# Selective state-space mixer with gating, output projection and routed low-rank update

A Trainium2 kernel in raw Bass, and a series of changes to it. Each change is traced through the code, then its result is given.

`tokens_part` fills `h_all`, `mixer_part` runs layer norm, a convolution, a selective scan and gating for B = 4 batches, and `output_part` projects the result and adds a routed low-rank update. In the mixer each batch has DC = 16 slots of N = 16 steps. Per step the scalar engine makes `decay`, GpSimd or the vector engine makes `drive`, the vector engine scans and multiplies by `c_bc`, and the tensor engine sums `prod` into `y_ps`. The rings `decay`, `drive` and `prod` hold four, two and three entries. The engines are ordered by explicit semaphores: in the mixer and the output part each counter is pre-raised by CREDIT, `done(count)` adds the same CREDIT to every target, and DMA semaphores move by 16.

## The inputs

The reference program's inputs, by name, type and shape:

~~~text
x: float32 [4, 128, 64, 2]
txt: float32 [4, 512, 1024]
L0_tok_log_dt: float32 [128]
L0_tok_B: float32 [128, 64, 2]
L0_tok_inv_A_real: float32 [128, 64]
L0_tok_A_imag: float32 [128, 64]
L0_attn_W_in: float32 [4096, 1024]
L0_attn_conv_w: float32 [2048, 4]
L0_attn_conv_b: float32 [2048]
L0_attn_Wx: float32 [96, 2048]
L0_attn_dt_ln_w: float32 [64]
L0_attn_b_ln_w: float32 [16]
L0_attn_c_ln_w: float32 [16]
L0_attn_Wdt: float32 [2048, 64]
L0_attn_dt_bias: float32 [2048]
L0_attn_A: float32 [2048, 16]
L0_attn_D_param: float32 [2048]
L0_attn_W_out: float32 [1024, 2048]
L0_ffn_A_w: float32 [512, 1024]
L0_ffn_B_w: float32 [1024, 512]
L0_ffn_Wq_w: float32 [16, 1024]
L0_ffn_keys: float32 [64, 16]
~~~

## The kernel

This version passes the check below. Parts that the changes do not touch are left out, as marked.

~~~python
import numpy as np
from contextlib import ExitStack
import concourse.bass as bass
from concourse import mybir
P = 128
F32 = mybir.dt.float32
F32R = mybir.dt.float32r
ALU = mybir.AluOpType
ACT = mybir.ActivationFunctionType
AX = mybir.AxisListType.X
B = 4
HS, NS = 128, 64
L = 1024
KC = L // P
TOK = 640
TT = TOK // P
HALF = TOK // 2
D = 2048
DC = D // P
N = 16
R = 64
RBC = R + 2 * N
TAPS = 4
E = 64
RANK = 8
RD = 16
BN = E * RANK
MC = BN // P
NA, NB1, NB2 = 16, 8, 8
NV = NA + NB1 + NB2
TWO_PI_HI = 6.28125
TWO_PI_MID = 0.0019350051879882812
TWO_PI_LO = 2 * np.pi - TWO_PI_HI - TWO_PI_MID
ROUND = 1.5 * 2.0 ** 23
PI_MAX = 3.1415925
LN_EPS = 1e-5
RMS_EPS = 1e-6
def tokens_part(nc, a, sem):
    with ExitStack() as ctx:
        sb = lambda name, shape: ctx.enter_context(nc.sbuf_tensor(name, shape, F32))
# ... lines 41 to 56 left out
        ps = [ctx.enter_context(nc.psum_tensor(f"t_ps{g}", [P, 8, 64], F32)) for g in range(8)]
# ... lines 58 to 67 left out
        def _(sp):
            n = 0
            for half in range(2):
                rows = slice(64 * half, 64 * half + 64)
                for dst, src in ((aim, a["aimT"]), (iar, a["iarT"]), (br, a["brT"]), (bi, a["biT"])):
                    sp.dma_start(dst[rows, :], src).then_inc(ld, 16)
                sp.dma_start(cr[rows, :, :], a["crT"]).then_inc(ld, 16)
                sp.dma_start(ci[rows, :, :], a["ciT"]).then_inc(ld, 16)
                n += 6
            sp.dma_start(ldt[:, :], a["log_dt"].partition_broadcast(P)).then_inc(ld, 16)
            sp.dma_start(cst[:, :], a["cst"]).then_inc(ld, 16)
            assert n + 2 == 14
            sp.wait_ge(ev, 8)
            for hh in range(2):
                for c in range(B):
                    p0 = 64 * hh + NA * c
                    dst = a["h_all"][c, 64 * hh:64 * hh + 64, :].rearrange("h (a b) -> a h b", a=NA)
                    sp.dma_start(dst, kout[p0:p0 + NA, :, :]).then_inc(st, 16)
            for c in range(B):
                sp.dma_start(a["h_all"][c, P:TOK, :], a["txt"][c]).then_inc(st, 16)
            sp.wait_ge(st, 16 * 12)
        count = [0]
# ... lines 90 to 92 left out
        def _(act):
            act.wait_ge(ld, 16 * 14)
            act.activation(small["dt"][:], ldt[:], ACT.Exp).then_inc(ac, 1)
            act.activation(small["are"][:], iar[:], ACT.Exp).then_inc(ac, 1)
            act.wait_ge(dv, marks_mag)
            act.activation(mag[:], mag[:], ACT.Exp).then_inc(ac, 1)
            for x, (t, m) in enumerate(((own, marks_arg[0]), (swp, marks_arg[1]))):
                act.wait_ge(dv, m)
                act.activation(t[:], t[:], ACT.Sin).then_inc(ac, 1)
# ... lines 102 to 187 left out
        def _(pe):
            pe.wait_ge(dv, marks["w"])
            for g in range(8):
                for x in range(8):
                    for hh in range(2):
                        h = 64 * hh + 8 * g + x
                        last = pe.matmul(ps[g][64 * hh:64 * hh + 64, x, :], w[:, h, :], e2[:, h, :],
                                         start=True, stop=True)
                last.then_inc(mm, 1)
CREDIT = 8
DMA = 16
RING_A, RING_U, RING_C = 4, 2, 3
SHARE = 4
def done(count):
    return count + CREDIT
def stored(count):
    return DMA * count + DMA
def over_chunks(eng, body):
    with eng.Fori(0, DC // 2 - 1) as c2:
        for place in range(2):
            body(2 * c2 + place, place, c2, False)
    for place in range(2):
        body(DC - 2 + place, place, DC // 2 - 1, place == 1)
def newton_step(dve, v, r, t, eps, counter, at):
    dve.scalar_tensor_tensor(out=t, in0=v, scalar=eps, in1=r, op0=ALU.add, op1=ALU.mult).then_inc(counter, 1)
    dve.wait_ge(counter, done(at + 1))
    dve.tensor_tensor(t, t, r, ALU.mult).then_inc(counter, 1)
    dve.wait_ge(counter, done(at + 2))
    dve.tensor_scalar(t, t, -0.5, 1.5, ALU.mult, ALU.add).then_inc(counter, 1)
    dve.wait_ge(counter, done(at + 3))
    dve.tensor_tensor(r, r, t, ALU.mult).then_inc(counter, 1)
    dve.wait_ge(counter, done(at + 4))
def row(t, i):
    return t[bass.ds(i, 1)].squeeze(0)
def mixer_part(nc, a, sem):
    with ExitStack() as ctx:
        sb = lambda name, shape: ctx.enter_context(nc.sbuf_tensor(name, shape, F32))
# ... lines 225 to 255 left out
        ssm_t = sb("ssm_t", [P, 3, TT])
        inv_count = sb("inv_count", [P, 3, TT])
        consts = sb("consts", [P, 3])
        zero = sb("zero", [1, P])
        bank_pair = lambda name: ctx.enter_context(nc.psum_tensor(name, [P, 2, 512], F32))
        y_ps, g0, state_ps = bank_pair("y_ps"), bank_pair("g0"), bank_pair("state_ps")
        STATES = 3
        states = state_ps[:].rearrange("p x t -> p (x t)")[:, 0:STATES * HALF].rearrange("p (s t) -> p s t", t=HALF)
        g1 = ctx.enter_context(nc.psum_tensor("g1", [P, 512], F32))
        ssm_ps = ctx.enter_context(nc.psum_tensor("ssm_ps", [P, 512], F32))
        h_first = b_bc[:].rearrange("p n t -> p (n t)")
        xn_out = decay[:].rearrange("p a t -> p (a t)")
        cst_ld, ht_ld, bc_st = sem("cst_ld"), pair("ht_ld"), sem("bc_st")
        h0_ld = [sem(f"h0_ld{t}") for t in range(TT)]
        xn_st, xn_ld = pair("xn_st"), sem("xn_ld")
        wu_ld, wg_ld, wdt_ld, uy_ld = pair("wu_ld"), pair("wg_ld"), pair("wdt_ld"), pair("uy_ld")
        bc_ld = [sem(f"bc_ld{g}") for g in range(4)]
        u_st, y_st = sem("u_st"), sem("y_st")
        names = ("setup ln_bn ln_stat ln_root ln_newton ln_xn ln_tr ln_cp u_mm u_raw u_tap u_conv u_sig u_act wx_mm "
# ... lines 275 to 280 left out
        with nc.Block() as credits:
            @credits.gpsimd
            def _(pool):
                for s in counters:
                    pool.sem_inc(s, CREDIT)
                for s in (u_st, y_st, *xn_st):
                    pool.sem_inc(s, DMA)
# ... lines 288 to 291 left out
        RMS_STEPS = 14
        first_banks = (g0, y_ps)
        def h_at(k, place):
            return h_first[:, L * k:L * k + L] if place is None else h_t[:, place]
        def over_first(eng, body):
# ... lines 297 to 301 left out
        def pool_drives(i, n):
            return (N - N // SHARE) * i + n + 1 - (n + 1) // SHARE
        def own_drives(i, n):
            return N // SHARE * i + (n + 1) // SHARE
        @block.sync
        def _(sp):
            for dst, src in ((w_x[:], a["w_x"]), (a_par[:], a["A"]), (conv_w[:], a["conv_w"]),
                             (conv_b, a["conv_b"]), (dt_bias, a["dt_bias"]), (d_par, a["D"]),
                             (ident[:], a["ident"])):
                sp.dma_start(dst, src).then_inc(cst_ld, DMA)
            for x, name in enumerate(("dt_ln", "b_ln", "c_ln")):
                lo, hi = (0, R, R + N, RBC)[x:x + 2]
                sp.dma_start(ln_w[:, lo:hi], a[name].partition_broadcast(P)).then_inc(cst_ld, DMA)
            def load_wu(c, place, j):
                sp.wait_ge(u_mm, done(j - 1))
                sp.dma_start(w_u[:, place], row(a["w_u"], c)).then_inc(wu_ld[place], DMA)
            def load_slot(c, place, i):
                sp.wait_ge(dl_mm, done(i - 1))
                sp.dma_start(w_dt[:, place], row(a["w_dt"], c)).then_inc(wdt_ld[place], DMA)
                sp.wait_ge(g_mm, done(2 * i - 2))
                sp.dma_start(w_g[:, place], row(a["w_g"], c)).then_inc(wg_ld[place], DMA)
                sp.wait_ge(y_st, stored(i - 1))
                sp.dma_start(u_y[:, place], row(a["u_scr"], i)).then_inc(uy_ld[place], DMA)
            def store_u(j):
                sp.wait_ge(u_act, done(j + 1))
                sp.dma_start(row(a["u_scr"], j), u_new[:]).then_inc(u_st, DMA)
            def store_y(b, c, place, i):
                sp.wait_ge(y_ok, done(i + 1))
                dst = a["y_scr"][TT * b:TT * b + TT, :, bass.ds(c, 1), :].squeeze(2).rearrange("t p k -> p t k")
                sp.dma_start(dst, u_y[:, place].rearrange("p (t k) -> p t k", t=TT)).then_inc(y_st, DMA)
            def broadcast_bc(b):
                sp.wait_ge(ssm_cp, done(2 * (b + 1)))
                sp.dma_start(a["bc_scr"][b], ssmT[R:RBC, :]).then_inc(bc_st, DMA)
                sp.wait_ge(bc_st, DMA * (b + 1))
                for g in range(4):
                    lo, hi = 4 * g, 4 * g + 4
                    k = N * (DC * b - 1) + hi
                    if b:
                        sp.wait_ge(drive_ok, done(pool_drives(DC * b - 1, hi - 1)))
                        sp.wait_ge(prod_ok, done(2 * k))
                    sp.dma_start(b_bc[:, lo:hi, :], a["bc_scr"][b, lo:hi, :].partition_broadcast(P)).then_inc(bc_ld[g], DMA)
                    sp.dma_start(c_bc[:, lo:hi, :],
                                 a["bc_scr"][b, N + lo:N + hi, :].partition_broadcast(P)).then_inc(bc_ld[g], DMA)
            def load_xn(b):
                for t in range(TT):
                    sp.dma_start(xnT[:, b % 2, :, P * t:P * t + P], a["xn_scr"][TT * b + t]).then_inc(xn_ld, DMA)
            for t in range(TT):
                sp.dma_start(h_at(t, None), row(a["h_rows"], t)).then_inc(h0_ld[t], DMA)
            load_wu(0, 0, 0)
            load_wu(1, 1, 1)
            with sp.Fori(0, DC // 2 - 1) as c2:
                for place in range(2):
                    c = 2 * c2 + place
                    load_wu(c + 2, place, c + 2)
                    store_u(c)
            for c in range(DC - 2, DC):
# ... lines 358 to 365 left out
            for b in range(B):
                ahead = b + 1 < B
                def slot(c, place, c2, last, b=b, ahead=ahead):
                    i = c + DC * b
                    if not last:
                        load_slot(c + 1, 1 - place, i + 1)
                        if ahead:
                            load_wu(c + 1, 1 - place, i + DC + 1)
                    if ahead:
                        store_u(i + DC)
                    if ahead and last:
                        sp.wait_ge(u_st, stored(DC * (b + 2)))
                        load_slot(0, 0, DC * (b + 1))
                        if b + 2 < B:
                            load_wu(0, 0, DC * (b + 2))
                            sp.wait_ge(g_mm, done(2 * DC * (b + 1)))
                            load_xn(b + 2)
                        broadcast_bc(b + 1)
                    store_y(b, c, place, i)
                over_chunks(sp, slot)
            sp.wait_ge(y_st, stored(DC * B))
        @block.scalar
        def _(act):
            def load_h(k, place):
                act.dma_start(h_t[:, place], row(a["h_rows"], k)).then_inc(ht_ld[place], DMA)
            def root(k):
                act.wait_ge(ln_stat, done(k + 1))
                act.activation(mv[:, 3:4], mv[:, 1:2], ACT.Ln, bias=consts[:, 0:1]).then_inc(ln_root, 1)
                act.wait_ge(ln_root, done(2 * k + 1))
                act.activation(mv[:, 2:3], mv[:, 3:4], ACT.Exp, scale=-0.5).then_inc(ln_root, 1)
            def norm_out(k, place, uses):
                act.wait_ge(ln_tr, done(k + 1))
                act.wait_ge(xn_st[place], stored(uses))
                act.copy(xn_out[:, L * place:L * place + L].rearrange("p (x k) -> p x k", x=2), state_ps[:]).then_inc(ln_cp, 1)
                act.wait_ge(ln_cp, done(k + 1))
                act.dma_start(row(a["xn_scr"], k), xn_out[:, L * place:L * place + L].rearrange("p (k t) -> p k t", t=P)
                              ).then_inc(xn_st[place], DMA)
            def u_out(c, j, bank):
# ... lines 404 to 408 left out
                act.activation(v2(u_new[:]), hv(bank), ACT.Identity, bias=conv_b[:, bass.ds(c, 1)],
                               scale=conv_w[:, bass.ds(c * TAPS + TAPS - 1, 1)]).then_inc(u_tap, 1)
            def sigmoid(t, x, counter, at):
                act.activation(t, x, ACT.Exp, scale=-1.0).then_inc(counter, 1)
                act.wait_ge(counter, done(at + 1))
                act.activation(t, t, ACT.Ln, bias=consts[:, 2:3]).then_inc(counter, 1)
                act.wait_ge(counter, done(at + 2))
                act.activation(t, t, ACT.Exp, scale=-1.0).then_inc(counter, 1)
            def u_sigmoid(j):
                act.wait_ge(u_conv, done(3 * j + 3))
                sigmoid(raw[:, TAPS - 1:], u_new[:], u_sig, 3 * j)
            def softplus(step, c, place, i, y_used):
                bias = dt_bias[:, bass.ds(c, 1)]
                if step == 0:
                    act.wait_ge(dl_mm, done(i + 1))
                    act.wait_ge(du_ok, done(i - 1))
                    act.wait_ge(dl_add, done(i))
                    act.wait_ge(y_ok, done(y_used))
                    act.activation(v2(delta[:, place]), hv(g0), ACT.Relu, bias=bias).then_inc(dl_act, 1)
                    act.activation(v2(sp_tmp[:]), hv(g0), ACT.Abs, bias=bias).then_inc(dl_act, 1)
                elif step == 1:
                    act.wait_ge(dl_act, done(4 * i + 2))
                    act.activation(sp_tmp[:], sp_tmp[:], ACT.Exp, scale=-1.0).then_inc(dl_act, 1)
                else:
                    act.wait_ge(dl_act, done(4 * i + 3))
                    act.activation(sp_tmp[:], sp_tmp[:], ACT.Ln, bias=consts[:, 2:3]).then_inc(dl_act, 1)
            def gate(x, i):
                act.wait_ge(g_mm, done(2 * i + x + 1))
                act.wait_ge(y_gate, done(i))
                act.copy(s_gate[:, half(x)], g1[:, 0:HALF]).then_inc(g_act, 1)
            def gate_sigmoid(i, steps):
                act.wait_ge(g_act, done(2 * i + 2))
                act.wait_ge(dl_add, done(steps))
                sigmoid(sp_tmp[:], s_gate[:], g_sig, 3 * i)
            def ssm_root(b):
# ... lines 444 to 447 left out
            def ssm_out(b):
                act.wait_ge(ssm_tr, done(b + 1))
                act.copy(ssmT[:, 0:4 * P], g0[0:RBC, 0, :]).then_inc(ssm_cp, 1)
                act.copy(ssmT[:, 4 * P:], g0[0:RBC, 1, 0:P]).then_inc(ssm_cp, 1)
            act.preload_act_table_set("natural_log_exp_and_others")
            act.wait_ge(setup, done(7))
            act.wait_ge(cst_ld, DMA * 10)
            load_h(TT, TT % 2)
            load_h(TT + 1, (TT + 1) % 2)
            root(0)
            for t in range(TT):
                if t + 1 < TT:
                    root(t + 1)
                act.wait_ge(ln_tr, done(t + 1))
                act.copy(xnT[:, 0, :, P * t:P * t + P],
                         first_banks[t % 2][:].rearrange("p x (k t) -> p (x k) t", t=P)).then_inc(ln_cp, 1)
            def first(c, place, c2, norm):
                k = c + TT
                u_out(c, c, first_banks[place])
                if norm:
                    root(k)
                u_sigmoid(c)
                if norm:
                    norm_out(k, 1 - place, c2)
                    if not isinstance(c, int) or k + 2 < B * TT:
                        load_h(k + 2, 1 - place)
# ... lines 474 to 478 left out
            for b in range(B):
# ... lines 480 to 482 left out
                def slot(c, place, c2, last, b=b, ahead=ahead):
                    i = c + DC * b
                    finish = ahead and last
                    for n in range(N):
                        k = N * i + n
                        if n == 0:
                            act.wait_ge(dl_add, done(i + 1))
                        act.wait_ge(scan_ok, done(2 * (k - RING_A + 1)))
                        act.activation(decay[:, n % RING_A], delta[:, place], ACT.Exp,
                                       scale=a_par[:, bass.ds(c * N + n, 1)]).then_inc(exp_ok, 1)
                        if n == (6 if finish else 8) and ahead:
                            u_out(c, i + DC, g0)
                        if n == (9 if finish else 13):
                            gate(0, i)
                        if 12 <= n < 15 and not last:
                            softplus(n - 12, c + 1, 1 - place, i + 1, i)
                        if n == (11 if finish else 15) and ahead:
                            u_sigmoid(i + DC)
                        if n == 15 and finish:
                            ssm_root(b + 1)
                    gate(1, i)
                    gate_sigmoid(i, i + 1 if last else i + 2)
                    if finish:
                        ssm_out(b + 1)
                over_chunks(act, slot)
        @block.gpsimd
        def _(pool):
            def silu(j):
                pool.wait_ge(u_sig, done(3 * j + 3))
                pool.tensor_tensor(u_new[:], u_new[:], raw[:, TAPS - 1:], ALU.mult).then_inc(u_act, 1)
            with pool.Fori(0, DC) as c:
                silu(c)
            for b in range(B):
                ahead = b + 1 < B
                def slot(c, place, c2, last, b=b, ahead=ahead):
                    i = c + DC * b
                    finish = ahead and last
                    for n in range(N):
                        k = N * i + n
                        if n == 0:
                            pool.wait_ge(du_ok, done(i + 1))
                        if n % 4 == 0:
                            pool.wait_ge(bc_ld[n // 4], 2 * DMA * (b + 1))
                        if n == 12 and finish:
                            silu(i + DC)
                        if n % SHARE == SHARE - 1:
                            continue
                        pool.wait_ge(scan_ok, done(2 * (k - RING_U + 1)))
                        pool.tensor_tensor(drive[:, n % RING_U], du[:, place], b_bc[:, n], ALU.mult).then_inc(drive_ok, 1)
                    if ahead and not last:
                        silu(i + DC)
                over_chunks(pool, slot)
        @block.vector
        def _(dve):
            def moments(k, place):
                for x in range(2):
                    dve.bn_stats(stats[:, 0 if place is None else place, x],
                                 h_at(k, place)[:, 512 * x:512 * x + 512]).then_inc(ln_bn, 1)
                dve.wait_ge(ln_bn, done(2 * k + 2))
                dve.wait_ge(ln_xn, done(k))
                dve.tensor_copy(carrier[:], stats[:, 0, 0, 0:1]).then_inc(ln_carried, 1)
                dve.bn_aggr(mv[:, 0:2], stats[:, 0 if place is None else place].rearrange("p x s -> p (x s)")).then_inc(ln_stat, 1)
            def normalize(k, place):
                dve.wait_ge(ln_root, done(2 * k + 2))
                newton_step(dve, mv[:, 1:2], mv[:, 2:3], mv[:, 3:4], LN_EPS, ln_newton, 4 * k)
                dve.tensor_scalar(h_at(k, place), h_at(k, place), mv[:, 0:1], mv[:, 2:3],
                                  ALU.subtract, ALU.mult).then_inc(ln_xn, 1)
            def conv(s, c, j):
# ... lines 551 to 556 left out
                dve.scalar_tensor_tensor(out=u_new[:], in0=raw[:, lo:lo + TOK],
                                         scalar=conv_w[:, bass.ds(c * TAPS + TAPS - 2 - s, 1)], in1=u_new[:],
                                         op0=ALU.mult, op1=ALU.add).then_inc(u_conv, 1)
            def step_size(place, i, uses):
                dve.wait_ge(dl_act, done(4 * i + 4))
                dve.tensor_tensor(delta[:, place], delta[:, place], sp_tmp[:], ALU.add).then_inc(dl_add, 1)
                dve.wait_ge(dl_add, done(i + 1))
                dve.wait_ge(uy_ld[place], DMA * uses)
                dve.tensor_tensor(du[:, place], delta[:, place], u_y[:, place], ALU.mult).then_inc(du_ok, 1)
            parts = ((0, R), (R, R + N), (R + N, RBC))
            def ssm_squares(b):
                at = RMS_STEPS * b
                dve.wait_ge(wx_mm, done(DC * (b + 1)))
                dve.tensor_copy(ssm[:].rearrange("p t r -> p (t r)"), ssm_ps[:, 0:TT * RBC]).then_inc(rms_dve, 1)
                dve.wait_ge(rms_dve, done(at + 1))
                dve.wait_ge(ln_tr, done(TT * B))
                sq = h_t[:, 0, 0:TT * RBC].rearrange("p (t r) -> p t r", r=RBC)
                dve.tensor_tensor(sq, ssm[:], ssm[:], ALU.mult).then_inc(rms_dve, 1)
                dve.wait_ge(rms_dve, done(at + 2))
                for x, (lo, hi) in enumerate(parts):
                    dve.tensor_reduce(ssm_ms[:, x], sq[:, :, lo:hi], AX, ALU.add).then_inc(rms_dve, 1)
                dve.wait_ge(rms_dve, done(at + 5))
                dve.tensor_tensor(ssm_ms[:], ssm_ms[:], inv_count[:], ALU.mult).then_inc(rms_dve, 1)
            def ssm_scale(b):
# ... lines 581 to 583 left out
                for x, (lo, hi) in enumerate(parts):
                    dve.tensor_tensor(ssm[:, :, lo:hi], ssm[:, :, lo:hi],
                                      ssm_r[:, x].unsqueeze(2).broadcast_to([P, TT, hi - lo]), ALU.mult).then_inc(rms_dve, 1)
                dve.wait_ge(rms_dve, done(at + 13))
                dve.tensor_tensor(ssm[:], ssm[:], ln_w[:].unsqueeze(1).broadcast_to([P, TT, RBC]), ALU.mult).then_inc(rms_dve, 1)
            dve.memset(consts[:, 0:1], LN_EPS).then_inc(setup, 1)
            dve.memset(consts[:, 1:2], RMS_EPS).then_inc(setup, 1)
            dve.memset(consts[:, 2:3], 1.0).then_inc(setup, 1)
            dve.memset(inv_count[:, 0], 1.0 / R).then_inc(setup, 1)
            dve.memset(inv_count[:, 1:3], 1.0 / N).then_inc(setup, 1)
            dve.memset(zero[:], 0.0).then_inc(setup, 1)
            dve.memset(raw[:, 0:TAPS - 1], 0.0).then_inc(setup, 1)
            dve.wait_ge(cst_ld, DMA * 10)
            dve.wait_ge(setup, done(7))
            for t in range(TT):
                dve.wait_ge(h0_ld[t], DMA)
                moments(t, None)
                normalize(t, None)
            def first(c, place, c2, norm):
                k = c + TT
                if norm:
                    dve.wait_ge(ht_ld[1 - place], DMA * (c2 + 1))
                    moments(k, 1 - place)
                for s in range(TAPS - 1):
                    conv(s, c, c)
                if norm:
                    normalize(k, 1 - place)
# ... lines 611 to 613 left out
            for b in range(B):
                ahead = b + 1 < B
                step_size(0, DC * b, DC // 2 * b + 1)
                def slot(c, place, c2, last, b=b, ahead=ahead):
                    i = c + DC * b
                    finish = ahead and last
                    def scan(h):
                        n, x = h // 2, h % 2
                        at = 2 * N * i + h
                        if x:
                            dve.wait_ge(scan_ok, done(at))
                        dve.wait_ge(prod_ok, done(at - h if h < STATES else at - STATES + 1))
                        dve.tensor_tensor_scan(states[:, h % STATES], decay[:, n % RING_A, half(x)], drive[:, n % RING_U, half(x)],
                                               states[:, (h - 1) % STATES, HALF - 1:HALF] if x else 0.0,
                                               ALU.mult, ALU.add).then_inc(scan_ok, 1)
                    def product(h):
                        n, x = h // 2, h % 2
                        dve.wait_ge(scan_ok, done(2 * N * i + h + 1))
                        if x == 0:
                            dve.wait_ge(sum_ok, done(N * i + n - RING_C + 1))
                        dve.tensor_tensor(prod[:, n % RING_C, half(x)], states[:, h % STATES], c_bc[:, n, half(x)],
                                          ALU.mult).then_inc(prod_ok, 1)
                    for n in range(N):
                        k = N * i + n
                        s0 = n - (6 if finish else 9)
                        if 0 <= s0 < 3 and ahead:
                            conv(s0, c, i + DC)
                        if n == 13 and finish:
                            ssm_squares(b + 1)
                        if n == 15 and finish:
                            ssm_scale(b + 1)
                        if n == 15 and not last:
                            step_size(1 - place, i + 1, c2 + (DC // 2 * b + 1 + place))
                        if n % 4 == 0:
                            dve.wait_ge(bc_ld[n // 4], 2 * DMA * (b + 1))
                        own = n % SHARE == SHARE - 1
                        if own:
                            dve.tensor_tensor(drive[:, n % RING_U], du[:, place], b_bc[:, n], ALU.mult).then_inc(drive_own, 1)
                        if own:
                            dve.wait_ge(drive_own, done(own_drives(i, n)))
                        else:
                            dve.wait_ge(drive_ok, done(pool_drives(i, n)))
                        dve.wait_ge(exp_ok, done(k + 1))
                        scan(2 * n)
                        if n:
                            product(2 * n - 1)
                        scan(2 * n + 1)
                        product(2 * n)
                    product(2 * N - 1)
                    dve.wait_ge(sum_ok, done(N * i + N))
                    dve.scalar_tensor_tensor(out=v2(u_y[:, place]), in0=v2(u_y[:, place]), scalar=d_par[:, bass.ds(c, 1)],
                                             in1=hv(y_ps), op0=ALU.mult, op1=ALU.add).then_inc(y_half, 1)
                    dve.wait_ge(y_half, done(i + 1))
                    dve.wait_ge(g_act, done(2 * i + 2))
                    dve.tensor_tensor(u_y[:, place], u_y[:, place], s_gate[:], ALU.mult).then_inc(y_gate, 1)
                    dve.wait_ge(y_gate, done(i + 1))
                    dve.wait_ge(g_sig, done(3 * i + 3))
                    dve.tensor_tensor(u_y[:, place], u_y[:, place], sp_tmp[:], ALU.mult).then_inc(y_ok, 1)
                over_chunks(dve, slot)
        @block.tensor
        def _(pe):
            def norm_transpose(k, place, bank):
                pe.wait_ge(ln_xn, done(k + 1))
                for m in range(KC):
                    last = pe.transpose(bank[:, m // 4, P * (m % 4):P * (m % 4) + P], h_at(k, place)[:, P * m:P * m + P], ident[:])
                last.then_inc(ln_tr, 1)
            def u_step(m, place, bank, xn):
                for x in range(2):
# ... lines 682 to 685 left out
            def u_first(place, c, uses):
                pe.wait_ge(wu_ld[place], DMA * uses)
                pe.wait_ge(u_tap, done(c - 1))
                for m in range(KC):
                    u_step(m, place, first_banks[place], 0)
# ... lines 691 to 697 left out
            def clear_ssm():
                pe.matmul(ssm_ps[:, 0:TT * RBC], zero[:], w_x[0:1, 0:TT * RBC], start=True, stop=False, skip_group_check=True)
            def wx(c, j):
                pe.wait_ge(u_act, done(j + 1))
                for t in range(TT):
                    last = pe.matmul(ssm_ps[:, RBC * t:RBC * t + RBC], u_new[:, P * t:P * t + P], w_x[:, bass.ds(c * RBC, RBC)],
                                     start=False, stop=False, skip_group_check=True)
                last.then_inc(wx_mm, 1)
# ... lines 706 to 710 left out
                last.then_inc(ssm_tr, 1)
            def step_product(place, i, uses):
                pe.wait_ge(wdt_ld[place], DMA * uses)
                for x in range(2):
                    last = pe.matmul(g0[:, x, 0:HALF], w_dt[:, place, :], ssmT[0:R, half(x)], start=True, stop=True)
                last.then_inc(dl_mm, 1)
            pe.wait_ge(cst_ld, DMA * 10)
            pe.wait_ge(setup, done(7))
            for t in range(TT):
                pe.wait_ge(ln_cp, done(t - 1))
                norm_transpose(t, None, first_banks[t % 2])
            clear_ssm()
            pe.wait_ge(ln_cp, done(TT))
            u_first(0, 0, 1)
            def first(c, place, c2, norm):
                if not isinstance(c, int) or c + 1 < DC:
                    u_first(1 - place, c + 1, c2 + 1 + place)
                wx(c, c)
                if norm:
                    pe.wait_ge(ln_cp, done(c + TT))
                    norm_transpose(c + TT, 1 - place, state_ps)
            over_first(pe, first)
            ssm_transpose(0)
            for b in range(B):
# ... lines 735 to 741 left out
                def slot(c, place, c2, last, b=b, ahead=ahead):
                    i = c + DC * b
                    j = i + DC
                    finish = ahead and last
                    for n in range(N):
                        k = N * i + n
                        if n == 0 and ahead:
                            pe.wait_ge(wu_ld[place], DMA * (c2 + (DC // 2 * (b + 1) + 1)))
                            pe.wait_ge(dl_act, done(4 * i + 4))
                        if ahead:
                            for m in ((2 * n, 2 * n + 1) if finish else range(3) if n == 0 else (n + 2,)):
                                if m < KC:
                                    u_step(m, place, g0, (b + 1) % 2)
                        g = n - (4 if finish else 6)
                        if g == 0:
                            pe.wait_ge(wg_ld[place], DMA * (c2 + (DC // 2 * b + 1)))
                            pe.wait_ge(g_act, done(2 * i))
                        if g == KC // 2:
                            pe.wait_ge(g_act, done(2 * i + 1))
                        if 0 <= g < KC:
                            gate_step(g, place, b % 2)
                        if n == 8 and not last:
                            if ahead:
                                pe.wait_ge(u_tap, done(j + 1))
                            else:
                                pe.wait_ge(dl_act, done(4 * i + 4))
                            step_product(1 - place, i + 1, c2 + (DC // 2 * b + 1 + place))
                        if n == 12 and finish:
                            wx(c, j)
                        if n == 0:
                            pe.wait_ge(y_half, done(i))
                        for x in range(2):
                            pe.wait_ge(prod_ok, done(2 * k + x + 1))
                            mm = pe.matmul(y_ps[:, x, 0:HALF], ident[:], prod[:, n % RING_C, half(x)],
                                           start=(n == 0), stop=(n == N - 1))
                        mm.then_inc(sum_ok, 1)
                    if ahead and not last:
                        wx(c, j)
                    if finish:
                        ssm_transpose(b + 1)
                over_chunks(pe, slot)
def output_part(nc, a, sem):
    TILES = B * TT
    with ExitStack() as ctx:
        sb = lambda name, shape: ctx.enter_context(nc.sbuf_tensor(name, shape, F32))
        pair = lambda name: [sem(f"{name}{x}") for x in range(2)]
        split = lambda name, shape: [ctx.enter_context(nc.sbuf_tensor(f"{name}_{x}", shape, F32R)) for x in ("hi", "lo")]
# ... lines 789 to 805 left out
        psum = lambda name, shape: ctx.enter_context(nc.psum_tensor(name, shape, F32))
# ... lines 807 to 815 left out
        with nc.Block() as credits:
            @credits.gpsimd
            def _(pool):
                for s in counters:
                    pool.sem_inc(s, CREDIT)
                for s in out_st:
                    pool.sem_inc(s, DMA)
        block = ctx.enter_context(nc.Block())
        SEL = 9
# ... lines 825 to 831 left out
        def _(sp):
            def load(q):
                sp.wait_ge(y_lo_ok, done(q))
                sp.dma_start(y_raw[:], row(a["y_scr"], q)).then_inc(y_ld, DMA)
            def load_h(q, place, uses):
                sp.wait_ge(out_st[place], stored(uses))
                sp.dma_start(h[:, place], row(a["h_rows"], q)).then_inc(h_ld[place], DMA)
            load(0)
            sp.dma_start(ident[:], a["ident"]).then_inc(ld, DMA)
            for c in range(DC):
                sp.wait_ge(w_lo_ok, done(c - len(stage) + 1))
                sp.dma_start(stage[c % len(stage)], a["w_out"][:, c, :]).then_inc(stage_ld[c % len(stage)], DMA)
            sp.wait_ge(w_lo_ok, done(DC - len(stage) + 1))
            load_h(0, 0, 0)
            for dst, src in ((w_q[:], a["w_q"]), (w_a[:], a["w_a"]), (keys[:], a["keysT"]), (w_b[:], a["w_b"])):
                sp.dma_start(dst, src).then_inc(ld, DMA)
            load(1)
            sp.wait_ge(w_lo_ok, done(DC))
            def tile(q, place, q2, last):
                if not last:
                    if not isinstance(q, int):
                        load(q + 2)
                    load_h(q + 1, 1 - place, q2 if place == 0 else q2 + 1)
                sp.wait_ge(out_ok, done(q + 1))
                sp.dma_start(row(a["out"], q), h[:, place]).then_inc(out_st[place], DMA)
            over_tiles(sp, tile)
            for s in out_st:
                sp.wait_ge(s, stored(TILES // 2))
        @block.tensor
        def _(pe):
            def project(q, weights, middle):
                pe.wait_ge(y_lo_ok, done(q + 1))
                pe.wait_ge(h2_ok, done(q))
                for c in range(DC):
                    weights(c)
                    if c == DC // 2:
                        middle()
                    for y, w in ((y_hi, w_hi), (y_hi, w_lo), (y_lo, w_hi)):
                        for x in range(2):
                            last = pe.matmul(o_ps[:, 512 * x:512 * x + 512], y[:, c, :], w[:, c, 512 * x:512 * x + 512],
                                             start=(c == 0 and w is w_hi and y is y_hi), stop=(c == DC - 1 and y is y_lo))
                last.then_inc(o_mm, 1)
            def gated_transposes(q):
                pe.wait_ge(zg_ok, done(q + 1))
                for m in range(MC):
                    mm = pe.transpose(t_ps[:, P * m:P * m + P], zg[:, P * m:P * m + P], ident[:])
                mm.then_inc(zt_mm, 1)
            project(0, lambda c: pe.wait_ge(w_lo_ok, done(c + 1)), lambda: None)
            pe.wait_ge(ld, DMA * 5)
            def tile(q, place, q2, last):
                pe.wait_ge(xn_ok, done(q + 1))
                pe.wait_ge(zt_cp, done(q))
                for m in range(KC):
                    mm = pe.transpose(t_ps[:, P * m:P * m + P], xn[:, P * m:P * m + P], ident[:])
                mm.then_inc(xt_mm, 1)
                pe.wait_ge(xt_cp, done(q + 1))
                for m in range(KC):
                    mm = pe.matmul(s_ps[0:RD, 0:P], w_q[:, m, :], xnT[:, m, :], start=(m == 0), stop=(m == KC - 1))
                mm.then_inc(q_mm, 1)
                pe.wait_ge(zg_ok, done(q))
                for m in range(KC):
                    mm = pe.matmul(z_ps[:], xnT[:, m, :], w_a[:, m, :], start=(m == 0), stop=(m == KC - 1))
                mm.then_inc(z_mm, 1)
                pe.wait_ge(q_cp, done(q + 1))
                pe.matmul(s_ps[:, P:P + E], qT[:], keys[:], start=True, stop=True).then_inc(s_mm, 1)
                if last:
                    gated_transposes(q)
                else:
                    project(q + 1, lambda c: None, lambda: gated_transposes(q))
                pe.wait_ge(zt_cp, done(q + 1))
                pe.wait_ge(out_ok, done(q))
                for m in range(MC):
                    for x in range(2):
                        mm = pe.matmul(f_ps[:, 512 * x:512 * x + 512], zgT[:, m, :], w_b[:, m, 512 * x:512 * x + 512],
                                       start=(m == 0), stop=(m == MC - 1))
                mm.then_inc(f_mm, 1)
            over_tiles(pe, tile)
        @block.scalar
        def _(act):
            def root(q):
                act.wait_ge(o_stat, done(q + 1))
                act.activation(mv[:, 2:3], mv[:, 1:2], ACT.Ln, bias=eps[:]).then_inc(o_root, 1)
                act.wait_ge(o_root, done(2 * q + 1))
                act.activation(mv[:, 3:4], mv[:, 2:3], ACT.Exp, scale=-0.5).then_inc(o_root, 1)
            act.preload_act_table_set("natural_log_exp_and_others")
            act.wait_ge(o_setup, done(1))
            def split_y(q):
                act.wait_ge(y_ld, DMA * (q + 1))
                act.wait_ge(o_mm, done(q))
                act.copy(y_hi[:], y_raw[:]).then_inc(y_hi_ok, 1)
            split_y(0)
            for c in range(DC):
                act.wait_ge(stage_ld[c % len(stage)], DMA * (c // len(stage) + 1))
                act.copy(w_hi[:, c], stage[c % len(stage)]).then_inc(w_hi_ok, 1)
            root(0)
            def tile(q, place, q2, last):
                if not last:
                    split_y(q + 1)
                act.wait_ge(xt_mm, done(q + 1))
                act.wait_ge(z_mm, done(q))
                act.copy(xnT[:].rearrange("p k t -> p (k t)"), t_ps[:]).then_inc(xt_cp, 1)
                act.wait_ge(q_mm, done(q + 1))
                act.copy(qT[:], s_ps[0:RD, 0:P]).then_inc(q_cp, 1)
                act.wait_ge(sel, done(SEL * q + 3))
                act.activation(ex[:], score[:], ACT.Exp, bias=scal[:, 0:1]).then_inc(sel_exp, 1)
                act.wait_ge(zt_mm, done(q + 1))
                act.wait_ge(f_mm, done(q))
                act.copy(zgT[:].rearrange("p m t -> p (m t)"), t_ps[:, 0:BN]).then_inc(zt_cp, 1)
                if not last:
                    root(q + 1)
            over_tiles(act, tile)
        @block.vector
        def _(dve):
            def front(q, place, uses):
                dve.wait_ge(o_mm, done(q + 1))
                dve.wait_ge(h_ld[place], DMA * uses)
                dve.tensor_tensor(h[:, place], h[:, place], o_ps[:], ALU.add).then_inc(h2_ok, 1)
                dve.wait_ge(h2_ok, done(q + 1))
                for x in range(2):
# ... lines 951 to 1004 left out
def build(nc, a):
    with ExitStack() as ctx:
        sem = lambda name: ctx.enter_context(nc.semaphore(name))
# ... lines 1008 to 1045 left out
def kernel(**inputs):
# ... lines 1047 to 1050 left out
    a = {k: nc.dram_tensor(f"in_{k}", v.shape, F32, kind="ExternalInput").ap() for k, v in arrays.items()}
    for name, shape in (("h_all", [B, TOK, L]), ("u_scr", [B * DC, P, TOK]), ("y_scr", [B * TT, P, DC, P]),
                        ("bc_scr", [B, 2 * N, TOK]), ("xn_scr", [B * TT, P, KC, P])):
        a[name] = nc.dram_tensor(name, shape, F32, kind="Internal").ap()
    out = nc.dram_tensor("out", [B, TOK, L], F32, kind="ExternalOutput").ap()
# ... lines 1056 to 1061 left out
~~~

## The check

Each version is built for the chip and then run in the instruction-level simulator with its race detector on. The run must end, and the outputs must be finite and agree with the reference within bounds. A version can fail by a data race (a PSUM bank conflict among them), a semaphore race, a deadlock, NaN or inf, wrong values, a read of memory that it has not written, or a refusal by the build. The simulator fills memory that was never written with NaN and refuses most reads of bytes that still belong to an earlier tile.

## Change 1, to the kernel above

~~~diff
--- before.py
+++ after.py
@@ -663,12 +663,11 @@
                     dve.wait_ge(sum_ok, done(N * i + N))
                     dve.scalar_tensor_tensor(out=v2(u_y[:, place]), in0=v2(u_y[:, place]), scalar=d_par[:, bass.ds(c, 1)],
                                              in1=hv(y_ps), op0=ALU.mult, op1=ALU.add).then_inc(y_half, 1)
+                    dve.wait_ge(g_sig, done(3 * i + 3))
+                    dve.tensor_tensor(s_gate[:], s_gate[:], sp_tmp[:], ALU.mult).then_inc(y_gate, 1)
+                    dve.wait_ge(y_gate, done(i + 1))
                     dve.wait_ge(y_half, done(i + 1))
-                    dve.wait_ge(g_act, done(2 * i + 2))
-                    dve.tensor_tensor(u_y[:, place], u_y[:, place], s_gate[:], ALU.mult).then_inc(y_gate, 1)
-                    dve.wait_ge(y_gate, done(i + 1))
-                    dve.wait_ge(g_sig, done(3 * i + 3))
-                    dve.tensor_tensor(u_y[:, place], u_y[:, place], sp_tmp[:], ALU.mult).then_inc(y_ok, 1)
+                    dve.tensor_tensor(u_y[:, place], u_y[:, place], s_gate[:], ALU.mult).then_inc(y_ok, 1)
                 over_chunks(dve, slot)
         @block.tensor
         def _(pe):
~~~

The vector engine now multiplies s_gate by sp_tmp in place, signalling y_gate, and then multiplies u_y by that combined gate once, signalling y_ok. Two things are to be checked: whether the one wait on g_sig covers both halves of s_gate that gate writes, and whether no later gate copy into s_gate can run before the final multiply into u_y has read it.

`gate(0, i)` and `gate(1, i)` each copy one half into `s_gate` and raise `g_act`, two per slot. `gate_sigmoid` opens with `act.wait_ge(g_act, done(2 * i + 2))`; `sigmoid` then reads `s_gate[:]` and raises `g_sig` three times. `done(3 * i + 3)` therefore follows both copies and also the Exp that reads `s_gate`, so the in-place product meets two complete halves. Waits on `y_gate` and `y_half` order both operands of the last multiply.

`gate(x, i)` waits for `y_gate` at `done(i)`, which now marks slot i - 1's product, not the multiply behind it. Other waits of the scalar engine come first. In a slot that is not last, `softplus` at n = 12 waits for `y_ok` at `done(i)`, and `gate(0, i)` follows at n = 13. In a last slot the earliest copy is at n = 9, after `scan_ok` at 2 * (16i + 9 - 3) = 32i + 12. A slot has 32 scans, so twelve scans of slot i are complete. They stand behind slot i - 1's multiply on the vector queue, which the Trainium skill's page "PSUM — Partial Sum Buffer" calls strict FIFO. No copy can overtake that read.

Verdict: it passes the check.

Result: the version passed the check.

## Change 2, to the kernel above

~~~diff
--- before.py
+++ after.py
@@ -194,7 +194,7 @@
                         last = pe.matmul(ps[g][64 * hh:64 * hh + 64, x, :], w[:, h, :], e2[:, h, :],
                                          start=True, stop=True)
                 last.then_inc(mm, 1)
-CREDIT = 8
+CREDIT = 4
 DMA = 16
 RING_A, RING_U, RING_C = 4, 2, 3
 SHARE = 4
@@ -259,8 +259,7 @@
         zero = sb("zero", [1, P])
         bank_pair = lambda name: ctx.enter_context(nc.psum_tensor(name, [P, 2, 512], F32))
         y_ps, g0, state_ps = bank_pair("y_ps"), bank_pair("g0"), bank_pair("state_ps")
-        STATES = 3
-        states = state_ps[:].rearrange("p x t -> p (x t)")[:, 0:STATES * HALF].rearrange("p (s t) -> p s t", t=HALF)
+        state = state_ps[:].rearrange("p x t -> p (x t)")[:, 0:TOK]
         g1 = ctx.enter_context(nc.psum_tensor("g1", [P, 512], F32))
         ssm_ps = ctx.enter_context(nc.psum_tensor("ssm_ps", [P, 512], F32))
         h_first = b_bc[:].rearrange("p n t -> p (n t)")
@@ -338,7 +337,7 @@
                     k = N * (DC * b - 1) + hi
                     if b:
                         sp.wait_ge(drive_ok, done(pool_drives(DC * b - 1, hi - 1)))
-                        sp.wait_ge(prod_ok, done(2 * k))
+                        sp.wait_ge(prod_ok, done(k))
                     sp.dma_start(b_bc[:, lo:hi, :], a["bc_scr"][b, lo:hi, :].partition_broadcast(P)).then_inc(bc_ld[g], DMA)
                     sp.dma_start(c_bc[:, lo:hi, :],
                                  a["bc_scr"][b, N + lo:N + hi, :].partition_broadcast(P)).then_inc(bc_ld[g], DMA)
@@ -387,6 +386,7 @@
         @block.scalar
         def _(act):
             def load_h(k, place):
+                act.wait_ge(ln_tr, done(k - 1))
                 act.dma_start(h_t[:, place], row(a["h_rows"], k)).then_inc(ht_ld[place], DMA)
             def root(k):
                 act.wait_ge(ln_stat, done(k + 1))
@@ -487,7 +487,7 @@
                         k = N * i + n
                         if n == 0:
                             act.wait_ge(dl_add, done(i + 1))
-                        act.wait_ge(scan_ok, done(2 * (k - RING_A + 1)))
+                        act.wait_ge(scan_ok, done(k - RING_A + 1))
                         act.activation(decay[:, n % RING_A], delta[:, place], ACT.Exp,
                                        scale=a_par[:, bass.ds(c * N + n, 1)]).then_inc(exp_ok, 1)
                         if n == (6 if finish else 8) and ahead:
@@ -527,7 +527,7 @@
                             silu(i + DC)
                         if n % SHARE == SHARE - 1:
                             continue
-                        pool.wait_ge(scan_ok, done(2 * (k - RING_U + 1)))
+                        pool.wait_ge(scan_ok, done(k - RING_U + 1))
                         pool.tensor_tensor(drive[:, n % RING_U], du[:, place], b_bc[:, n], ALU.mult).then_inc(drive_ok, 1)
                     if ahead and not last:
                         silu(i + DC)
@@ -617,22 +617,11 @@
                 def slot(c, place, c2, last, b=b, ahead=ahead):
                     i = c + DC * b
                     finish = ahead and last
-                    def scan(h):
-                        n, x = h // 2, h % 2
-                        at = 2 * N * i + h
-                        if x:
-                            dve.wait_ge(scan_ok, done(at))
-                        dve.wait_ge(prod_ok, done(at - h if h < STATES else at - STATES + 1))
-                        dve.tensor_tensor_scan(states[:, h % STATES], decay[:, n % RING_A, half(x)], drive[:, n % RING_U, half(x)],
-                                               states[:, (h - 1) % STATES, HALF - 1:HALF] if x else 0.0,
-                                               ALU.mult, ALU.add).then_inc(scan_ok, 1)
-                    def product(h):
-                        n, x = h // 2, h % 2
-                        dve.wait_ge(scan_ok, done(2 * N * i + h + 1))
-                        if x == 0:
-                            dve.wait_ge(sum_ok, done(N * i + n - RING_C + 1))
-                        dve.tensor_tensor(prod[:, n % RING_C, half(x)], states[:, h % STATES], c_bc[:, n, half(x)],
-                                          ALU.mult).then_inc(prod_ok, 1)
+                    def product(n):
+                        k = N * i + n
+                        dve.wait_ge(scan_ok, done(k + 1))
+                        dve.wait_ge(sum_ok, done(k - RING_C + 1))
+                        dve.tensor_tensor(prod[:, n % RING_C], state, c_bc[:, n], ALU.mult).then_inc(prod_ok, 1)
                     for n in range(N):
                         k = N * i + n
                         s0 = n - (6 if finish else 9)
@@ -649,17 +638,17 @@
                         own = n % SHARE == SHARE - 1
                         if own:
                             dve.tensor_tensor(drive[:, n % RING_U], du[:, place], b_bc[:, n], ALU.mult).then_inc(drive_own, 1)
+                        if n:
+                            product(n - 1)
                         if own:
                             dve.wait_ge(drive_own, done(own_drives(i, n)))
                         else:
                             dve.wait_ge(drive_ok, done(pool_drives(i, n)))
                         dve.wait_ge(exp_ok, done(k + 1))
-                        scan(2 * n)
-                        if n:
-                            product(2 * n - 1)
-                        scan(2 * n + 1)
-                        product(2 * n)
-                    product(2 * N - 1)
+                        dve.wait_ge(prod_ok, done(k))
+                        dve.tensor_tensor_scan(state, decay[:, n % RING_A], drive[:, n % RING_U], 0.0,
+                                               ALU.mult, ALU.add).then_inc(scan_ok, 1)
+                    product(N - 1)
                     dve.wait_ge(sum_ok, done(N * i + N))
                     dve.scalar_tensor_tensor(out=v2(u_y[:, place]), in0=v2(u_y[:, place]), scalar=d_par[:, bass.ds(c, 1)],
                                              in1=hv(y_ps), op0=ALU.mult, op1=ALU.add).then_inc(y_half, 1)
@@ -770,8 +759,8 @@
                             wx(c, j)
                         if n == 0:
                             pe.wait_ge(y_half, done(i))
+                        pe.wait_ge(prod_ok, done(k + 1))
                         for x in range(2):
-                            pe.wait_ge(prod_ok, done(2 * k + x + 1))
                             mm = pe.matmul(y_ps[:, x, 0:HALF], ident[:], prod[:, n % RING_C, half(x)],
                                            start=(n == 0), stop=(n == N - 1))
                         mm.then_inc(sum_ok, 1)
~~~

The two half-length scans per n become one full-length scan into a single state, counter targets follow, CREDIT falls to 4, and load_h gains a wait on ln_tr. Two things are to be checked: whether every done target stays non-negative with the smaller CREDIT, and whether ln_tr can reach done(k - 1) without work that the scalar engine issues only after load_h.

The credits block raises each counter by CREDIT and `done` adds the same 4, so real counts are unchanged. The scan loop's lowest targets come at k = 0: `done(k - RING_A + 1)` is 4 - 3 = 1, `done(k - RING_C + 1)` is 2 and `done(k - RING_U + 1)` is 3. They are positive and met from the start.

`load_h(TT, TT % 2)` has k = 5, so its new wait asks `ln_tr` for `done(4)` = 8, that is, four `norm_transpose` calls. The call stands on the scalar engine ahead of `root(0)`. Only `norm_transpose` raises `ln_tr`, and its first call waits for `ln_xn` at `done(1)` = 5. That increment comes from `normalize(0, None)` on the vector engine, which first waits for `ln_root` at `done(2)` = 6. Both of those increments come from `root(0)`.

The circle closes. The scalar engine holds with `ln_tr` at 4, so `root(0)` is never issued and `ln_root` stays at 4. The vector engine stays in `normalize`, `ln_xn` stays at 4, and the tensor engine makes no transpose. `ln_tr` never leaves 4, and the mixer deadlocks in its first phase.

Verdict: it deadlocks.

Result: the version deadlocked.

~~~text
DeadlockException: Deadlock detected!
simulate(): machine quiescent with 29 timeline(s) still parked — deadlock:
  core 0 I-1131: parked on SemWait { wait: SyncWait { sync_type: semaphore, id: 138, ant_name: Some("ln_tr"), wait_mode: sem_ge_imm, wait_value: Some(8), wait_reg: None }, receive_overhead_ns: 4 }
  core 0 I-11920: parked on SemWait { wait: SyncWait { sync_type: semaphore, id: 140, ant_name: Some("u_mm"), wait_mode: sem_ge_reg, wait_value: None, wait_reg: Some("SP_tmp_465") }, receive_overhead_ns: 0 }
  core 0 I-3880: parked on SemWait { wait: SyncWait { sync_type: semaphore, id: 144, ant_name: Some("u_sig"), wait_mode: sem_ge_reg, wait_value: None, wait_reg: Some("Pool_tmp_3877") }, receive_overhead_ns: 35 }
[cut]
~~~

## Change 3, to the kernel above

~~~diff
--- before.py
+++ after.py
@@ -259,8 +259,7 @@
         zero = sb("zero", [1, P])
         bank_pair = lambda name: ctx.enter_context(nc.psum_tensor(name, [P, 2, 512], F32))
         y_ps, g0, state_ps = bank_pair("y_ps"), bank_pair("g0"), bank_pair("state_ps")
-        STATES = 3
-        states = state_ps[:].rearrange("p x t -> p (x t)")[:, 0:STATES * HALF].rearrange("p (s t) -> p s t", t=HALF)
+        state = state_ps[:].rearrange("p x t -> p (x t)")[:, 0:TOK]
         g1 = ctx.enter_context(nc.psum_tensor("g1", [P, 512], F32))
         ssm_ps = ctx.enter_context(nc.psum_tensor("ssm_ps", [P, 512], F32))
         h_first = b_bc[:].rearrange("p n t -> p (n t)")
@@ -338,7 +337,7 @@
                     k = N * (DC * b - 1) + hi
                     if b:
                         sp.wait_ge(drive_ok, done(pool_drives(DC * b - 1, hi - 1)))
-                        sp.wait_ge(prod_ok, done(2 * k))
+                        sp.wait_ge(prod_ok, done(k))
                     sp.dma_start(b_bc[:, lo:hi, :], a["bc_scr"][b, lo:hi, :].partition_broadcast(P)).then_inc(bc_ld[g], DMA)
                     sp.dma_start(c_bc[:, lo:hi, :],
                                  a["bc_scr"][b, N + lo:N + hi, :].partition_broadcast(P)).then_inc(bc_ld[g], DMA)
@@ -487,7 +486,7 @@
                         k = N * i + n
                         if n == 0:
                             act.wait_ge(dl_add, done(i + 1))
-                        act.wait_ge(scan_ok, done(2 * (k - RING_A + 1)))
+                        act.wait_ge(scan_ok, done(k - RING_A + 1))
                         act.activation(decay[:, n % RING_A], delta[:, place], ACT.Exp,
                                        scale=a_par[:, bass.ds(c * N + n, 1)]).then_inc(exp_ok, 1)
                         if n == (6 if finish else 8) and ahead:
@@ -527,7 +526,7 @@
                             silu(i + DC)
                         if n % SHARE == SHARE - 1:
                             continue
-                        pool.wait_ge(scan_ok, done(2 * (k - RING_U + 1)))
+                        pool.wait_ge(scan_ok, done(k - RING_U + 1))
                         pool.tensor_tensor(drive[:, n % RING_U], du[:, place], b_bc[:, n], ALU.mult).then_inc(drive_ok, 1)
                     if ahead and not last:
                         silu(i + DC)
@@ -617,22 +616,11 @@
                 def slot(c, place, c2, last, b=b, ahead=ahead):
                     i = c + DC * b
                     finish = ahead and last
-                    def scan(h):
-                        n, x = h // 2, h % 2
-                        at = 2 * N * i + h
-                        if x:
-                            dve.wait_ge(scan_ok, done(at))
-                        dve.wait_ge(prod_ok, done(at - h if h < STATES else at - STATES + 1))
-                        dve.tensor_tensor_scan(states[:, h % STATES], decay[:, n % RING_A, half(x)], drive[:, n % RING_U, half(x)],
-                                               states[:, (h - 1) % STATES, HALF - 1:HALF] if x else 0.0,
-                                               ALU.mult, ALU.add).then_inc(scan_ok, 1)
-                    def product(h):
-                        n, x = h // 2, h % 2
-                        dve.wait_ge(scan_ok, done(2 * N * i + h + 1))
-                        if x == 0:
-                            dve.wait_ge(sum_ok, done(N * i + n - RING_C + 1))
-                        dve.tensor_tensor(prod[:, n % RING_C, half(x)], states[:, h % STATES], c_bc[:, n, half(x)],
-                                          ALU.mult).then_inc(prod_ok, 1)
+                    def product(n):
+                        k = N * i + n
+                        dve.wait_ge(scan_ok, done(k + 1))
+                        dve.wait_ge(sum_ok, done(k - RING_C + 1))
+                        dve.tensor_tensor(prod[:, n % RING_C], state, c_bc[:, n], ALU.mult).then_inc(prod_ok, 1)
                     for n in range(N):
                         k = N * i + n
                         s0 = n - (6 if finish else 9)
@@ -649,17 +637,17 @@
                         own = n % SHARE == SHARE - 1
                         if own:
                             dve.tensor_tensor(drive[:, n % RING_U], du[:, place], b_bc[:, n], ALU.mult).then_inc(drive_own, 1)
+                        if n:
+                            product(n - 1)
                         if own:
                             dve.wait_ge(drive_own, done(own_drives(i, n)))
                         else:
                             dve.wait_ge(drive_ok, done(pool_drives(i, n)))
                         dve.wait_ge(exp_ok, done(k + 1))
-                        scan(2 * n)
-                        if n:
-                            product(2 * n - 1)
-                        scan(2 * n + 1)
-                        product(2 * n)
-                    product(2 * N - 1)
+                        dve.wait_ge(prod_ok, done(k))
+                        dve.tensor_tensor_scan(state, decay[:, n % RING_A], drive[:, n % RING_U], 0.0,
+                                               ALU.mult, ALU.add).then_inc(scan_ok, 1)
+                    product(N - 1)
                     dve.wait_ge(sum_ok, done(N * i + N))
                     dve.scalar_tensor_tensor(out=v2(u_y[:, place]), in0=v2(u_y[:, place]), scalar=d_par[:, bass.ds(c, 1)],
                                              in1=hv(y_ps), op0=ALU.mult, op1=ALU.add).then_inc(y_half, 1)
@@ -770,8 +758,8 @@
                             wx(c, j)
                         if n == 0:
                             pe.wait_ge(y_half, done(i))
+                        pe.wait_ge(prod_ok, done(k + 1))
                         for x in range(2):
-                            pe.wait_ge(prod_ok, done(2 * k + x + 1))
                             mm = pe.matmul(y_ps[:, x, 0:HALF], ident[:], prod[:, n % RING_C, half(x)],
                                            start=(n == 0), stop=(n == N - 1))
                         mm.then_inc(sum_ok, 1)
~~~

The half-length scans and products over three rotating states become one full-length scan and product per n on a single state, with waits recounted. Two things are to be checked: whether every wait on scan_ok and prod_ok, broadcast_bc included, counts one increment per n, and whether state is rewritten only after product(n - 1) has read it.

The vector engine now raises `scan_ok` and `prod_ok` once per n. The scalar engine waits for `done(k - RING_A + 1)`, scans through k - 4, the last reader of `decay[:, n % RING_A]`. GpSimd waits for `done(k - RING_U + 1)`, scans through k - 2, the last reader of its `drive` entry. The tensor engine waits for `prod_ok` at `done(k + 1)` and then reads both halves of `prod`. In `broadcast_bc`, k = N * (DC * b - 1) + hi counts every product through step hi - 1 of the previous batch's last slot, which covers every use of `c_bc[:, lo:hi, :]` before the reload. All four count singly.

At step n the vector engine issues `product(n - 1)`, which waits for `scan_ok` at N * i + n, then `dve.wait_ge(prod_ok, done(k))`, then the scan. k products include `product(n - 1)`; at n = 0 they include the previous slot's `product(N - 1)`. `state` is therefore read before it is rewritten. One scan from 0.0 over 640 columns carries across column 320 by itself, where the second half previously took the first half's last column as its start. The 640 columns fit in the 1024 of `state_ps`.

Verdict: it passes the check.

Result: the version passed the check.

## Change 4, on top of change 1

~~~diff
--- before.py
+++ after.py
@@ -265,7 +265,7 @@
         ssm_ps = ctx.enter_context(nc.psum_tensor("ssm_ps", [P, 512], F32))
         h_first = b_bc[:].rearrange("p n t -> p (n t)")
         xn_out = decay[:].rearrange("p a t -> p (a t)")
-        cst_ld, ht_ld, bc_st = sem("cst_ld"), pair("ht_ld"), sem("bc_st")
+        id_ld, cst_ld, ht_ld, bc_st = sem("id_ld"), sem("cst_ld"), pair("ht_ld"), sem("bc_st")
         h0_ld = [sem(f"h0_ld{t}") for t in range(TT)]
         xn_st, xn_ld = pair("xn_st"), sem("xn_ld")
         wu_ld, wg_ld, wdt_ld, uy_ld = pair("wu_ld"), pair("wg_ld"), pair("wdt_ld"), pair("uy_ld")
@@ -305,13 +305,9 @@
             return N // SHARE * i + (n + 1) // SHARE
         @block.sync
         def _(sp):
-            for dst, src in ((w_x[:], a["w_x"]), (a_par[:], a["A"]), (conv_w[:], a["conv_w"]),
-                             (conv_b, a["conv_b"]), (dt_bias, a["dt_bias"]), (d_par, a["D"]),
-                             (ident[:], a["ident"])):
-                sp.dma_start(dst, src).then_inc(cst_ld, DMA)
-            for x, name in enumerate(("dt_ln", "b_ln", "c_ln")):
-                lo, hi = (0, R, R + N, RBC)[x:x + 2]
-                sp.dma_start(ln_w[:, lo:hi], a[name].partition_broadcast(P)).then_inc(cst_ld, DMA)
+            sp.dma_start(ident[:], a["ident"]).then_inc(id_ld, DMA)
+            for t in range(TT):
+                sp.dma_start(h_at(t, None), row(a["h_rows"], t)).then_inc(h0_ld[t], DMA)
             def load_wu(c, place, j):
                 sp.wait_ge(u_mm, done(j - 1))
                 sp.dma_start(w_u[:, place], row(a["w_u"], c)).then_inc(wu_ld[place], DMA)
@@ -345,9 +341,13 @@
             def load_xn(b):
                 for t in range(TT):
                     sp.dma_start(xnT[:, b % 2, :, P * t:P * t + P], a["xn_scr"][TT * b + t]).then_inc(xn_ld, DMA)
-            for t in range(TT):
-                sp.dma_start(h_at(t, None), row(a["h_rows"], t)).then_inc(h0_ld[t], DMA)
             load_wu(0, 0, 0)
+            for dst, src in ((conv_w[:], a["conv_w"]), (conv_b, a["conv_b"]), (w_x[:], a["w_x"]), (a_par[:], a["A"]),
+                             (dt_bias, a["dt_bias"]), (d_par, a["D"])):
+                sp.dma_start(dst, src).then_inc(cst_ld, DMA)
+            for x, name in enumerate(("dt_ln", "b_ln", "c_ln")):
+                lo, hi = (0, R, R + N, RBC)[x:x + 2]
+                sp.dma_start(ln_w[:, lo:hi], a[name].partition_broadcast(P)).then_inc(cst_ld, DMA)
             load_wu(1, 1, 1)
             with sp.Fori(0, DC // 2 - 1) as c2:
                 for place in range(2):
@@ -434,7 +434,7 @@
                     act.activation(sp_tmp[:], sp_tmp[:], ACT.Ln, bias=consts[:, 2:3]).then_inc(dl_act, 1)
             def gate(x, i):
                 act.wait_ge(g_mm, done(2 * i + x + 1))
-                act.wait_ge(y_gate, done(i))
+                act.wait_ge(y_ok, done(i))
                 act.copy(s_gate[:, half(x)], g1[:, 0:HALF]).then_inc(g_act, 1)
             def gate_sigmoid(i, steps):
                 act.wait_ge(g_act, done(2 * i + 2))
@@ -451,7 +451,6 @@
                 act.copy(ssmT[:, 4 * P:], g0[0:RBC, 1, 0:P]).then_inc(ssm_cp, 1)
             act.preload_act_table_set("natural_log_exp_and_others")
             act.wait_ge(setup, done(7))
-            act.wait_ge(cst_ld, DMA * 10)
             load_h(TT, TT % 2)
             load_h(TT + 1, (TT + 1) % 2)
             root(0)
@@ -461,6 +460,7 @@
                 act.wait_ge(ln_tr, done(t + 1))
                 act.copy(xnT[:, 0, :, P * t:P * t + P],
                          first_banks[t % 2][:].rearrange("p x (k t) -> p (x k) t", t=P)).then_inc(ln_cp, 1)
+            act.wait_ge(cst_ld, DMA * 9)
             def first(c, place, c2, norm):
                 k = c + TT
                 u_out(c, c, first_banks[place])
@@ -593,12 +593,12 @@
             dve.memset(inv_count[:, 1:3], 1.0 / N).then_inc(setup, 1)
             dve.memset(zero[:], 0.0).then_inc(setup, 1)
             dve.memset(raw[:, 0:TAPS - 1], 0.0).then_inc(setup, 1)
-            dve.wait_ge(cst_ld, DMA * 10)
             dve.wait_ge(setup, done(7))
             for t in range(TT):
                 dve.wait_ge(h0_ld[t], DMA)
                 moments(t, None)
                 normalize(t, None)
+            dve.wait_ge(cst_ld, DMA * 9)
             def first(c, place, c2, norm):
                 k = c + TT
                 if norm:
@@ -713,11 +713,12 @@
                 for x in range(2):
                     last = pe.matmul(g0[:, x, 0:HALF], w_dt[:, place, :], ssmT[0:R, half(x)], start=True, stop=True)
                 last.then_inc(dl_mm, 1)
-            pe.wait_ge(cst_ld, DMA * 10)
+            pe.wait_ge(id_ld, DMA)
             pe.wait_ge(setup, done(7))
             for t in range(TT):
                 pe.wait_ge(ln_cp, done(t - 1))
                 norm_transpose(t, None, first_banks[t % 2])
+            pe.wait_ge(cst_ld, DMA * 9)
             clear_ssm()
             pe.wait_ge(ln_cp, done(TT))
             u_first(0, 0, 1)
~~~

The identity and first h rows load first, ident gets its own semaphore id_ld, the cst_ld waits move later with a count of nine, and gate waits on y_ok. Two things are to be checked: whether every read of a constant counted by cst_ld follows its engine's wait for all nine loads, and whether y_ok at done(i) covers the last read of s_gate without blocking progress.

The two load loops put six and three DMAs on `cst_ld`, so `DMA * 9` is the full count. Ahead of them `load_wu(0, 0, 0)` waits for `done(-1)` = 7 against a credit of 8, so they issue freely. Before its moved wait the scalar engine runs `root`, which reads `mv` and the memset `consts`, and copies PSUM banks. The vector engine runs `moments` and `normalize` on h rows, `stats` and `mv`. The tensor engine runs `norm_transpose`, whose `ident` follows `pe.wait_ge(id_ld, DMA)`. `conv_w` and `conv_b` enter with `first`, `w_x` with `clear_ssm`, and the others later still, all behind the nine.

In the version it starts from, the multiply that raises `y_ok` is a slot's last read of `s_gate`. `done(i)` counts slots 0 to i - 1, so it covers that read. For slot i - 1 this multiply needs `sum_ok` at 16i and `g_sig` at 3i. The scalar engine's part in them, the decays, `softplus` and `gate_sigmoid` of slot i - 1, is issued before its slot i and so before `gate(0, i)`. Nothing in that chain needs a slot i copy, so the wait ends.

Verdict: it passes the check.

Result: the version passed the check.

## Change 5, on top of change 3

~~~diff
--- before.py
+++ after.py
@@ -194,7 +194,7 @@
                         last = pe.matmul(ps[g][64 * hh:64 * hh + 64, x, :], w[:, h, :], e2[:, h, :],
                                          start=True, stop=True)
                 last.then_inc(mm, 1)
-CREDIT = 8
+CREDIT = 4
 DMA = 16
 RING_A, RING_U, RING_C = 4, 2, 3
 SHARE = 4
@@ -337,7 +337,7 @@
                     k = N * (DC * b - 1) + hi
                     if b:
                         sp.wait_ge(drive_ok, done(pool_drives(DC * b - 1, hi - 1)))
-                        sp.wait_ge(prod_ok, done(k))
+                        sp.wait_ge(prod_ok, done(2 * k))
                     sp.dma_start(b_bc[:, lo:hi, :], a["bc_scr"][b, lo:hi, :].partition_broadcast(P)).then_inc(bc_ld[g], DMA)
                     sp.dma_start(c_bc[:, lo:hi, :],
                                  a["bc_scr"][b, N + lo:N + hi, :].partition_broadcast(P)).then_inc(bc_ld[g], DMA)
~~~

CREDIT is lowered from 8 to 4, and the wait on prod_ok in broadcast_bc asks for done(2 * k) instead of done(k). Two things are to be checked: whether the smallest count passed to done stays non-negative after the credit is added, and whether prod_ok can reach done(2 * k) before the products that need the broadcast b_bc and c_bc.

CREDIT enters both the pre-raise and every `done`, so a met condition stays met. The scan loop's lowest count is k - RING_A + 1 = -3 at k = 0, which becomes 1; k - RING_C + 1 becomes 2. The smaller credit does not block these waits.

In the version it starts from, `product(n)` raises `prod_ok` once per n, 16 per slot and 256 per batch. `broadcast_bc(1)` is called in the last slot of batch 0. For g = 0 there, hi = 4 and k = 16 * 15 + 4 = 244, so `done(2 * k)` is 488 + 4 = 492. All of batch 0 brings `prod_ok` to 256 + 4 = 260. The missing 232 must come from products of batch 1.

In batch 1 the vector engine meets `dve.wait_ge(bc_ld[n // 4], 2 * DMA * (b + 1))` at n = 0, a target of 64. Batch 0's two loads left `bc_ld[0]` at 32, and the other 32 come from the DMAs behind the sync engine's `prod_ok` wait. The vector engine waits for those loads and the sync engine for those products, so `prod_ok` stays at 260 and both stop for good.

Verdict: it deadlocks.

Result: the version deadlocked.

~~~text
DeadlockException: Deadlock detected!
simulate(): machine quiescent with 21 timeline(s) still parked — deadlock:
  Core 0: DVE waits for SP, SP waits for DVE.
  The program has branches, so an instruction said to be still to come may never run.
  Core 0: DVE is stuck at I-12234 (FusedRegOps, just before kernel.py:648): bc_ld0 (Sem126) is 32 and must be >= 64. SP I-675 (DMACopy, kernel.py:341) would add 16, but SP is stuck at it; 5 more instructions would add to it.
  Core 0: SP is stuck at I-675 (DMACopy, kernel.py:341): prod_ok (Sem162) is 260 and must be >= 492. DVE I-5904 (TensorTensor, kernel.py:623) would add 1, but comes 5 instructions after I-12234, where DVE is stuck; 191 more instructions would add to it.
[cut]
~~~

## Change 6, on top of change 4

~~~diff
--- before.py
+++ after.py
@@ -642,14 +642,9 @@
                             ssm_squares(b + 1)
                         if n == 15 and finish:
                             ssm_scale(b + 1)
-                        if n == 15 and not last:
-                            step_size(1 - place, i + 1, c2 + (DC // 2 * b + 1 + place))
                         if n % 4 == 0:
                             dve.wait_ge(bc_ld[n // 4], 2 * DMA * (b + 1))
-                        own = n % SHARE == SHARE - 1
-                        if own:
-                            dve.tensor_tensor(drive[:, n % RING_U], du[:, place], b_bc[:, n], ALU.mult).then_inc(drive_own, 1)
-                        if own:
+                        if n % SHARE == SHARE - 1:
                             dve.wait_ge(drive_own, done(own_drives(i, n)))
                         else:
                             dve.wait_ge(drive_ok, done(pool_drives(i, n)))
@@ -658,8 +653,14 @@
                         if n:
                             product(2 * n - 1)
                         scan(2 * n + 1)
+                        m = n + 1
+                        if m % SHARE == SHARE - 1:
+                            dve.wait_ge(scan_ok, done(2 * (N * i + m - RING_U + 1)))
+                            dve.tensor_tensor(drive[:, m % RING_U], du[:, place], b_bc[:, m], ALU.mult).then_inc(drive_own, 1)
                         product(2 * n)
                     product(2 * N - 1)
+                    if not last:
+                        step_size(1 - place, i + 1, c2 + (DC // 2 * b + 1 + place))
                     dve.wait_ge(sum_ok, done(N * i + N))
                     dve.scalar_tensor_tensor(out=v2(u_y[:, place]), in0=v2(u_y[:, place]), scalar=d_par[:, bass.ds(c, 1)],
                                              in1=hv(y_ps), op0=ALU.mult, op1=ALU.add).then_inc(y_half, 1)
~~~

The vector engine computes its own share of drive one n earlier, between scan(2 * n + 1) and product(2 * n), and calls step_size after the last product. Two things are to be checked: whether the scan_ok wait ensures that drive[:, m % RING_U] has been read before it is overwritten, and whether the later step_size still supplies dl_add and du_ok without a circular wait.

The early drive runs at n = 2, 6, 10 and 14 for m = n + 1 and writes `drive[:, 1]`, last read by the two scans of step n - 1. With RING_U = 2 its wait is `scan_ok` at 2 * (16i + n), both halves of every step through n - 1. `b_bc[:, m]` lies in group m // 4 = n // 4, awaited two steps before. Step m waits for `drive_own` before scanning, and four such drives per slot match `own_drives`. GpSimd's next write to that entry, two steps after m, waits for the scans of m.

`step_size` for slot i + 1 needs `dl_act` at 4i + 8, raised by `softplus` at n = 12 to 14 of slot i. It also needs `uy_ld`, whose load waits for `y_st` at `stored(i)`, the stores of slots below i. Its `dl_add` brings the count to i + 2 and releases `gate_sigmoid(i, i + 2)`, which raises `g_sig` to 3i + 3. The vector engine waits for that `g_sig` only after `step_size`. The other engines' remaining waits for the new `dl_add` and `du_ok` belong to slot i + 1 or later, so no link leads back.

Verdict: it passes the check.

Result: the version passed the check.
